# A change to a kernel

A Trainium2 kernel in raw Bass. Each change is traced through the code before it is run; then its result is given, and at the end why.

## The inputs

From the reference program:

~~~python
kernel_name = 'mk_flamingo_gated_d1_seqx_r4_5eb448'
~~~

The reference program's inputs, by name, type and shape:

~~~text
x: float32 [16, 128, 512]
ctx_2048: float32 [16, 128, 512]
g_xattn: float32 [1]
g_ffn: float32 [1]
L0_xattn_Wq: float32 [128, 128]
L0_xattn_bq: float32 [128]
L0_xattn_Wk: float32 [128, 128]
L0_xattn_bk: float32 [128]
L0_xattn_Wv: float32 [128, 128]
L0_xattn_bv: float32 [128]
L0_xattn_Wo: float32 [128, 128]
L0_xattn_bo: float32 [128]
L0_ffn_W_up: float32 [2048, 512]
L0_ffn_W_gate: float32 [2048, 512]
L0_ffn_W_down: float32 [512, 2048]
~~~

## The kernel

This version passes the check below. Parts that the changes do not touch are left out, as marked.

~~~python
import numpy as np
import concourse.bass as bass
from concourse import mybir
from contextlib import ExitStack
BATCH, CH, SEQ = 16, 128, 512
HEADS = 8
HD = CH // HEADS
EXPERT = 2048
P = 128
TT = SEQ // P
ET = EXPERT // P
GROUP = HEADS // 2
PAIR = 2
PAIRS = BATCH // PAIR
TILES = HEADS * TT
QUADS = TILES // GROUP
QK_SCALE = 16.0
SHIFT = QK_SCALE * QK_SCALE
XN_SCALE = 2048.0
HID_SCALE = 16.0
LAG = 6
SMALL = 5 * CH + 5
MAGIC = 1.5 * 2.0 ** 23
SHIFT_ROW = 96
LN_EPS = 1e-5
TERNARY_EPS = 1e-8
S_OT1, S_OBACK, S_WO, S_ROW1 = 3, 5, 7, 8
S_QPROJ, S_KPROJ, S_VPROJ, S_XT0, S_XT1, S_OT0, S_ROW0 = 11, 13, 15, 17, 19, 22, 25
W_ABS_AT = ((-2, 16), (0, 4), (1, 4))
W_SUM_AT = ((-1, 0), (0, 9), (1, 9))
W_SCALE_AT = ((-1, 1), (0, 10), (1, 10))
W_ROUND_AT = ((-1, 2), (0, 13), (1, 13))
W_QUANT_AT = ((-1, 8), (0, 18), (1, 18))
S_DOWN = 2
S_FFN = 22
def flamingo_block(nc, x, ctxt, attn_weights, rotary, wupT, wgateT, wdownT, out):
    f32, f16 = mybir.dt.float32, mybir.dt.float16
    ALU, ACT, AX = mybir.AluOpType, mybir.ActivationFunctionType, mybir.AxisListType
    ctx = ExitStack()
    with ctx:
        def sb(name, shape, dt=f32):
            return ctx.enter_context(nc.sbuf_tensor(name, shape, dt))
        def sem(name):
            return ctx.enter_context(nc.semaphore(name))
        arena = sb("arena", [P, 16384])
        stage_a = arena[:, 0:8192]
        stage_b = arena[:, 8192:16384]
        w_up = sb("w_up", [P, TT, EXPERT], f16)
        w_gate = sb("w_gate", [P, TT, EXPERT], f16)
        w_down = arena[:, 12288:16384].bitcast(f16).rearrange("p (t d) -> p t d", t=ET)
# ... lines 51 to 57 left out
        q_st = [sb(f"q_st{i}", [P, HEADS, SEQ], f16) for i in range(2)]
        k_st = [sb(f"k_st{i}", [P, HEADS, SEQ], f16) for i in range(2)]
# ... lines 60 to 64 left out
        cos_sb, sin_sb = tables[:, 0, :], tables[:, 1, :]
        qb, kb, rq, rk = (sb(n, [P, SEQ]) for n in ("qb", "kb", "rq", "rk"))
        q_hl, k_hl = sb("q_hl", [P, 2, SEQ], f16), sb("k_hl", [P, 2, SEQ], f16)
# ... lines 68 to 81 left out
        ones = sb("ones", [P, P])
# ... lines 83 to 88 left out
        half_neg = sb("half_neg", [P, 1])
        tgate = sb("tgate", [P, 2])
        bq16, bk16, tbo = sb("bq16", [P, 1]), sb("bk16", [P, 1]), sb("tbo", [P, 1])
        asum = sb("asum", [P, 3, 4])
        wscale = sb("wscale", [P, 3])
        wsum = sb("wsum", [P, 3])
        winv = sb("winv", [P, 3])
        magic = sb("magic", [P, 1])
        up_half = sb("up_half", [P, 1])
        yc1, yc2, y_coef = sb("yc1", [P, 1]), sb("yc2", [P, 1]), sb("y_coef", [P, 1])
        q_scr = nc.dram_tensor("q_scr", [2, P, SEQ], f16, kind="Internal").ap()
        k_scr = nc.dram_tensor("k_scr", [2, P, SEQ], f16, kind="Internal").ap()
        def bank(name):
            return ctx.enter_context(nc.psum_tensor(name, [P, 512], f32))
# ... lines 103 to 106 left out
        ff_ps = [bank("ff_ps0"), bank("ff_ps1")]
        misc16 = misc[:, :].bitcast(f16)
        consts_set, ident_set = sem("consts_set"), sem("ident_set")
        small_loaded, tables_loaded, dve_small = sem("small_loaded"), sem("tables_loaded"), sem("dve_small")
        rows_zero, v_ones = sem("rows_zero"), sem("v_ones")
        gate_tanh = sem("gate_tanh")
        up_loaded, gate_loaded, down_loaded = ([sem(f"{n}_loaded{c}") for c in range(4)] for n in ("up", "gate", "down"))
        w_loaded = [up_loaded, gate_loaded, down_loaded]
        abs_done, wsum_ready, wscale_done, winv_done = (sem(n) for n in ("abs_done", "wsum_ready", "wscale_done", "winv_done"))
        rounded, clipped_above, quant_done = sem("rounded"), sem("clipped_above"), sem("quant_done")
        xin_loaded = [sem("xin_loaded0"), sem("xin_loaded1")]
        cin_loaded = [sem("cin_loaded0"), sem("cin_loaded1")]
        xres_loaded = [sem("xres_loaded0"), sem("xres_loaded1")]
        bn1_done, mv1_done, ve1_done, rstd1_done, xn_done = (sem(n) for n in ("bn1_done", "mv1_done", "ve1_done", "rstd1_done", "xn_done"))
        q_ready, k_ready, v_ready = sem("q_ready"), sem("k_ready"), sem("v_ready")
        qb_done, kb_done, v_done = sem("qb_done"), sem("kb_done"), sem("v_done")
        rq_done, rk_done = sem("rq_done"), sem("rk_done")
        rope_q, rope_k = sem("rope_q"), sem("rope_k")
        qhi_done, khi_done, qlo_done, klo_done = (sem(n) for n in ("qhi_done", "khi_done", "qlo_done", "klo_done"))
        scr_written = sem("scr_written")
        st_loaded = [sem("st_loaded0"), sem("st_loaded1")]
# ... lines 128 to 139 left out
        def wait(eng, s, value, total=None):
            if isinstance(value, int):
                if total is not None:
                    value = min(value, total)
                if value <= 0:
                    return
            eng.wait_ge(s, value)
        def carry_wait(eng):
            eng.sem_inc(passed, 1)
        def exists(b, count=BATCH):
            return part[0] != "front" and (not isinstance(b, int) or 0 <= b < count)
        def front_of(b):
            return part[0] != "rest" and (not isinstance(b, int) or 0 <= b < BATCH)
        part = ["all"]
        def is_at(b, n):
            return isinstance(b, int) and b == n
        def stands_at(b, s, at):
            return part[0] != "front" and isinstance(b, int) and (b, s) == at
        def pairs(eng, iteration, last=PAIRS - 2):
            iteration(-1, 0)
            part[0] = "front"
            iteration(-1, 1)
            part[0] = "rest"
            iteration(-1, 1)
            part[0] = "all"
            for p in (0, 1):
                for e in range(PAIR):
                    iteration(p, e)
            with eng.Fori(2, last + 1) as p:
                for e in range(PAIR):
                    iteration(p, e)
            for p in range(last + 1, PAIRS + 2):
                for e in range(PAIR):
                    iteration(p, e)
        def up_gate_span(S):
            n = [min(max(16 * ET * k // (2 * TILES - 1 - S_FFN), 0), 16 * ET) for k in (S - S_FFN, S - S_FFN + 1)]
            return range(*n)
        def ffn_tile_at(S):
            done = [n // 16 for n in up_gate_span(S) if n % 16 == 15]
            return done[0] if done else None
        @block.tensor
        def _(pe):
            MM, TR = nc.tensor.matmul, nc.tensor.transpose
            def weight_sum(m):
                pe.wait_ge(consts_set, 2)
                pe.wait_ge(abs_done, 4 * (m + 1))
                if m:
                    pe.wait_ge(wscale_done, m)
                MM(ff_ps[0][:, 0:4], ones[:, :], asum[:, m, :], start=True, stop=True).then_inc(wsum_ready, 1)
            def iteration(p, e):
                b = PAIR * p + e
                for s in range(TILES):
                    S = TILES * e + s
                    if exists(b):
# ... lines 194 to 199 left out
                        MM(st_ps[s % 2][:, :], k_st[e][0:SHIFT_ROW + 1, h, P * j:P * j + P], q_st[e][0:SHIFT_ROW + 1, h, :],
                           start=True, stop=True).then_inc(st_ready, 1)
                    mb, m = (b, s + TILES - LAG) if s < LAG else (b + 1, s - LAG)
                    me = e if s < LAG else 1 - e
                    if exists(mb):
                        if m == 0 and (is_at(mb, 0) or is_at(mb, 1)):
                            pe.wait_ge(consts_set, 6)
                            pe.wait_ge(rows_zero, 4)
                        if m == 0:
                            wait(pe, st_loaded[me], 128 * (p + 2 if e else p + 1))
                        h, j = m // TT, m % TT
                        wait(pe, mx_done, TILES * mb + m - 1)
                        MM(mx_ps[m % 2][:, :], q_st[me][0:SHIFT_ROW, h, P * j:P * j + P],
                           k_st[me][0:SHIFT_ROW, h, :], start=True, stop=True).then_inc(mx_ready, 1)
                    if exists(p - 1, PAIRS):
                        for n in up_gate_span(S):
# ... lines 216 to 287 left out
                    if s == S_WO and exists(b - 1):
                        wait(pe, o_ch_done, b)
                        MM(misc[:, :], wo_sb, o_ch[:, :], start=True, stop=True).then_inc(wo_ready, 1)
                    if s == S_QPROJ and front_of(b + 2):
                        if is_at(b, -2):
                            pe.wait_ge(small_loaded, 16)
                        wait(pe, xn_done, b + 3)
                        wait(pe, attn_done, b)
                        wait(pe, max_row_done, 2 * b + 2, 2 * BATCH)
                        MM(misc[:, :], wq_sb, xin[e][:, :], start=True, stop=True).then_inc(q_ready, 1)
                    if s == S_KPROJ and front_of(b + 2):
                        wait(pe, cin_loaded[e], 16 * (p + 2))
                        wait(pe, qb_done, b + 3)
                        MM(misc[:, :], wk_sb, cin[e][:, :], start=True, stop=True).then_inc(k_ready, 1)
                    if s == S_VPROJ and exists(b + 1):
                        wait(pe, kb_done, b + 3, BATCH)
# ... lines 304 to 326 left out
        def _(act):
            def load_weights(m, src):
                stage = stage_b if m == 1 else stage_a
                for c in range(4):
                    act.dma_start(stage[:, 2048 * c:2048 * c + 2048], src[:, 2048 * c:2048 * c + 2048]).then_inc(w_loaded[m][c], 16)
            act.wait_ge(small_loaded, 16)
            nc.scalar.activation(tgate[:, :], gates, ACT.Tanh).then_inc(gate_tanh, 1)
            act.wait_ge(cin_loaded[0], 16)
            load_weights(0, wupT)
            def quarter(m, c):
                stage = stage_b if m == 1 else stage_a
                return stage[:, 2048 * c:2048 * c + 2048]
            def ternary_quarter(m, c):
                if m == 2:
                    return w_down[:, 4 * c:4 * c + 4, :].rearrange("p t d -> p (t d)")
                return (w_up, w_gate)[m][:, c, :]
            def abs_rows(m, c):
                act.wait_ge(w_loaded[m][c], 16)
                if m == 2:
                    act.wait_ge(quant_done, 16)
                nc.scalar.activation(ternary_quarter(m, c), quarter(m, c), ACT.Abs,
                                     accum_out=asum[:, m, c:c + 1]).then_inc(abs_done, 1)
            def round_quarter(m, c):
                act.wait_ge(winv_done, m + 1)
                act.wait_ge(abs_done, 4 * m + c + 1)
                nc.scalar.activation(quarter(m, c), quarter(m, c), ACT.Identity, bias=magic[:, :],
                                     scale=winv[:, m:m + 1]).then_inc(rounded, 1)
            def iteration(p, e):
                b = PAIR * p + e
                for s in range(TILES):
                    S = TILES * e + s
                    if exists(b):
                        wait(act, st_ready, TILES * b + s + 1)
                        if s % 4 == 0:
                            wait(act, pv_done, QUADS * b + s // 4 - 1)
# ... lines 362 to 386 left out
                    if s == S_QPROJ + 1 and front_of(b + 2):
                        wait(act, q_ready, b + 3)
                        wait(act, qlo_done, b + 2)
                        if is_at(b, -2):
                            act.wait_ge(dve_small, 1)
                        nc.scalar.activation(qb[:, :], misc[:, :], ACT.Identity, bias=bq16[:, :],
                                             scale=QK_SCALE).then_inc(qb_done, 1)
                    if s == S_KPROJ + 1 and front_of(b + 2):
                        wait(act, k_ready, b + 3)
                        wait(act, klo_done, b + 2)
                        nc.scalar.activation(kb[:, :], misc[:, :], ACT.Identity, bias=bk16[:, :],
                                             scale=QK_SCALE).then_inc(kb_done, 1)
                    t = ffn_tile_at(S - 1)
                    if t is not None and exists(p - 1, PAIRS):
                        wait(act, ug_ready, ET * (p - 1) + t + 1)
                        wait(act, hu_done, ET * (p - 1) + t - 1)
                        nc.scalar.activation(th[:, t % 2, :], ff_ps[t % 2][:, 0:256], ACT.Tanh,
                                             scale=up_half[:, :]).then_inc(tanh_done, 1)
                    for m in range(3):
                        for c in range(4):
                            if stands_at(b, s - c, W_ABS_AT[m]):
                                abs_rows(m, c)
                            if stands_at(b, s - c, W_ROUND_AT[m]):
                                round_quarter(m, c)
                    if stands_at(b, s, (-1, 6)):
                        act.wait_ge(st_loaded[1], 128)
                        load_weights(1, wgateT)
                    if stands_at(b, s, (0, 3)):
                        act.wait_ge(quant_done, 8)
                        load_weights(2, wdownT)
            pairs(act, iteration)
        @block.vector
        def _(dve):
            V = nc.vector
            V.memset(magic[:, :], MAGIC)
            dve.wait_ge(small_loaded, 16)
            V.tensor_scalar(bq16[:, :], biases[:, 0:1], QK_SCALE, None, ALU.mult)
            V.tensor_scalar(bk16[:, :], biases[:, 1:2], QK_SCALE, None, ALU.mult).then_inc(dve_small, 1)
            dve.wait_ge(gate_tanh, 1)
            V.tensor_scalar(tbo[:, :], biases[:, 2:3], tgate[:, 0:1], None, ALU.mult).then_inc(dve_small, 1)
            def weight_scale(m):
                dve.wait_ge(wsum_ready, m + 1)
                V.reduce_sum(wsum[:, m:m + 1], ff_ps[0][:, 0:4], axis=AX.X).then_inc(wscale_done, 1)
                dve.wait_ge(wscale_done, m + 1)
                V.tensor_scalar(wscale[:, m:m + 1], wsum[:, m:m + 1], 1.0 / (EXPERT * SEQ), TERNARY_EPS,
                                ALU.mult, ALU.add).then_inc(dve_small, 1)
                dve.wait_ge(dve_small, 2 + m + 1)
                V.reciprocal(winv[:, m:m + 1], wscale[:, m:m + 1]).then_inc(winv_done, 1)
            def quantise(m, c):
                src = [stage_a, stage_b, stage_a][m][:, 1024 * c:1024 * c + 1024]
                if m < 2:
                    dst = [w_up, w_gate][m][:, c // 2, 1024 * (c % 2):1024 * (c % 2) + 1024]
                else:
                    dst = w_down[:, 2 * c:2 * c + 2, :].rearrange("p t d -> p (t d)")
                dve.wait_ge(rounded, 4 * m + c // 2 + 1)
                V.tensor_scalar(dst, src, MAGIC + 1.0, MAGIC, ALU.min, ALU.subtract).then_inc(clipped_above, 1)
                dve.wait_ge(clipped_above, 8 * m + c + 1)
                V.tensor_scalar(dst, dst, -1.0, None, ALU.max).then_inc(quant_done, 1)
            def ffn_constants():
                V.tensor_scalar(up_half[:, :], wscale[:, 0:1], 0.5 / XN_SCALE, None, ALU.mult)
                V.tensor_tensor(yc1[:, :], wscale[:, 0:1], wscale[:, 1:2], ALU.mult).then_inc(dve_small, 1)
                dve.wait_ge(dve_small, 6)
                V.tensor_tensor(yc2[:, :], yc1[:, :], wscale[:, 2:3], ALU.mult).then_inc(dve_small, 1)
                dve.wait_ge(dve_small, 7)
                V.tensor_scalar(y_coef[:, :], yc2[:, :], tgate[:, 1:2], 0.5 * HID_SCALE, ALU.mult,
                                ALU.mult).then_inc(dve_small, 1)
                dve.wait_ge(dve_small, 8)
            swap = [(i + HD // 2) % HD + HD * (i // HD) for i in range(32)]
            def iteration(p, e):
                b = PAIR * p + e
                for s in range(TILES):
                    S = TILES * e + s
# ... lines 459 to 464 left out
                    if (s == LAG - 1 and exists(b)) or (s == LAG + 15 and exists(b + 1)):
# ... lines 466 to 468 left out
                        V.tensor_scalar(max16[:, 16 * half:16 * half + 16], maxima[:, 16 * half:16 * half + 16],
                                        1.0 / SHIFT, None, ALU.mult).then_inc(max16_done, 1)
                    if (s == S_ROW1 + 1 and exists(b)) or (s == S_ROW0 + 1 and exists(b + 1)):
                        rb, half = (b, 1) if s == S_ROW1 + 1 else (b + 1, 0)
                        wait(dve, maxT_ready, 2 * rb + half + 1)
                        wait(dve, row_loaded[half], 16 * rb)
                        V.tensor_copy(max_row[half][:, :], misc16[0:16, 0:P]).then_inc(max_row_done, 1)
                    if s == 1 and front_of(b + 2):
                        wait(dve, xin_loaded[e], 16 * (p + 2))
                        wait(dve, ve1_done, b + 2)
                        V.bn_stats(stats1[:, :], xin[e][:, :]).then_inc(bn1_done, 1)
                        wait(dve, bn1_done, b + 3)
                        carry_wait(dve)
                        V.bn_aggr(mv1[:, :], stats1[:, :]).then_inc(mv1_done, 1)
                    if s == 4 and front_of(b + 2):
                        wait(dve, rstd1_done, b + 3)
                        V.tensor_scalar(xin[e][:, :], xin[e][:, :], mv1[:, 0:1], rstd1[:, :], ALU.subtract,
                                        ALU.mult).then_inc(xn_done, 1)
                    if stands_at(b, s, (-2, 5)):
                        for t in (q_st[0], k_st[0], q_st[1], k_st[1]):
                            V.memset(t[64:SHIFT_ROW, :, :].rearrange("p h t -> p (h t)").bitcast(f32),
                                     0.0).then_inc(rows_zero, 1)
                    if (s == S_OT1 + 1 and exists(b - 1)) or (s == S_OT0 + 1 and exists(b)):
                        ob, g = (b - 1, 1) if s == S_OT1 + 1 else (b, 0)
                        wait(dve, oT_ready, 2 * ob + g + 1)
# ... lines 494 to 520 left out
                    if s == S_QPROJ + 2 and front_of(b + 2):
                        wait(dve, qb_done, b + 3)
                        wait(dve, rope_q, 3 * (b + 2))
                        carry_wait(dve)
                        V.stream_shuffle(rq[:, :], qb[:, :], swap).then_inc(rq_done, 1)
                    if s == S_KPROJ + 2 and front_of(b + 2):
                        wait(dve, kb_done, b + 3)
                        wait(dve, rope_k, 3 * (b + 2))
                        carry_wait(dve)
                        V.stream_shuffle(rk[:, :], kb[:, :], swap).then_inc(rk_done, 1)
                    if s == S_VPROJ + 1 and exists(b + 1):
                        wait(dve, v_ready, b + 2)
                        wait(dve, pv_done, QUADS * b)
                        V.tensor_tensor(v_sb[1 - e][:, :, :, 0:HD],
                                        misc[:, :].rearrange("p (t h c) -> p t h c", t=TT, c=HD),
                                        bv_sb.rearrange("p (h c) -> p h c", c=HD).unsqueeze(1)
                                        .to_broadcast([P, TT, HEADS, HD]), ALU.add).then_inc(v_done, 1)
                    if s == 18 and front_of(b + 2):
                        wait(dve, rope_q, 3 * (b + 3))
                        wait(dve, scr_written, 32 * (b + 2))
                        V.tensor_copy(q_hl[:, 0, :], qb[:, :]).then_inc(qhi_done, 1)
                    if s == 21 and front_of(b + 2):
                        wait(dve, rope_k, 3 * (b + 3))
                        V.tensor_copy(k_hl[:, 0, :], kb[:, :]).then_inc(khi_done, 1)
                    t = ffn_tile_at(S - 1)
                    if t is not None and exists(p - 1, PAIRS):
                        n = ET * (p - 1) + t
                        wait(dve, tanh_done, n + 1)
                        wait(dve, hb_done, n)
                        V.scalar_tensor_tensor(out=hu, in0=th[:, t % 2, :], scalar=1.0,
                                               in1=ff_ps[t % 2][:, 0:256], op0=ALU.add, op1=ALU.mult).then_inc(hu_done, 1)
                        wait(dve, hu_done, n + 1)
                        wait(dve, hlo_done, n - 1)
# ... lines 554 to 559 left out
                    if e == 0 and s in (S_DOWN + 8, S_DOWN + 16) and exists(p - 2, PAIRS):
# ... lines 561 to 564 left out
                        V.scalar_tensor_tensor(out=y_out[:, i, :], in0=ff_ps[i][:, :], scalar=y_coef[:, :],
                                               in1=x1_res[:, i, :], op0=ALU.mult, op1=ALU.add).then_inc(y_done, 1)
                    for m in range(3):
                        if stands_at(b, s, W_SCALE_AT[m]):
                            weight_scale(m)
                            if m == 2:
                                ffn_constants()
                        for c in range(8):
                            if stands_at(b, s - c, W_QUANT_AT[m]):
                                quantise(m, c)
            pairs(dve, iteration)
        @block.gpsimd
        def _(pool):
            G = nc.gpsimd
            G.memset(half_neg[:, :], -0.5).then_inc(consts_set, 1)
            def constants():
                G.memset(ones[:, :], 1.0).then_inc(consts_set, 1)
                G.memset(ident[:, :], 0.0).then_inc(ident_set, 1)
                G.memset(ident16[:, :], 0.0).then_inc(ident_set, 1)
                pool.wait_ge(ident_set, 2)
                for t in (ident, ident16):
                    G.affine_select(out=t[:, :], in_=t[:, :], compare_op=ALU.not_equal, fill=1.0, base=0,
                                    pattern=[[-1, P]], channel_multiplier=1).then_inc(consts_set, 1)
                for i in range(2):
                    pool.wait_ge(consts_set, 4 + i)
                    G.memset(k_st[i][SHIFT_ROW:SHIFT_ROW + 1, :, :], -SHIFT).then_inc(consts_set, 1)
                pool.wait_ge(consts_set, 6)
                for i in range(2):
                    G.memset(v_sb[i][:, :, :, HD:2 * HD], 1.0).then_inc(v_ones, 1)
            def iteration(p, e):
                b = PAIR * p + e
                for s in range(TILES):
                    S = TILES * e + s
                    if s == 1 and front_of(b + 2):
                        wait(pool, mv1_done, b + 3)
                        wait(pool, rstd1_done, b + 2)
                        carry_wait(pool)
                        G.tensor_scalar(ve1[:, :], mv1[:, 1:2], LN_EPS, None, ALU.add).then_inc(ve1_done, 1)
                        wait(pool, ve1_done, b + 3)
                        wait(pool, xn_done, b + 2)
                        G.tensor_tensor(rstd1[:, :], ve1[:, :], half_neg[:, :], ALU.pow).then_inc(rstd1_done, 1)
                    if stands_at(b, s, (-2, 2)):
                        constants()
                    if s == S_WO + 3 and exists(b - 1):
                        wait(pool, mv2_done, b)
                        carry_wait(pool)
                        G.tensor_scalar(ve2[:, :], mv2[:, 1:2], LN_EPS, None, ALU.add).then_inc(rstd2_step, 1)
                        wait(pool, rstd2_step, 3 * (b - 1) + 1)
                        G.tensor_tensor(rstd2[:, :], ve2[:, :], half_neg[:, :], ALU.pow).then_inc(rstd2_step, 1)
                        wait(pool, rstd2_step, 3 * (b - 1) + 2)
                        wait(pool, xn2_done, b - 1)
                        carry_wait(pool)
                        G.tensor_scalar(rstd2s[:, :], rstd2[:, :], XN_SCALE, None, ALU.mult).then_inc(rstd2_step, 1)
                    if s == S_WO + 5 and exists(b - 1):
                        wait(pool, xhi_done, b)
                        G.tensor_tensor(x_hl[1 - e][:, 1, :], xn2[:, :], x_hl[1 - e][:, 0, :],
                                        ALU.subtract).then_inc(xlo_done, 1)
                    for s0, src, turned, turned_done, steps in ((15, qb, rq, rq_done, rope_q), (18, kb, rk, rk_done, rope_k)):
                        if s == s0 and front_of(b + 2):
                            wait(pool, turned_done, b + 3)
                            if is_at(b, -2):
                                pool.wait_ge(tables_loaded, 16)
                            G.tensor_tensor(src[:, :], src[:, :], cos_sb, ALU.mult).then_inc(steps, 1)
                        if s == s0 + 1 and front_of(b + 2):
                            G.tensor_tensor(turned[:, :], turned[:, :], sin_sb, ALU.mult).then_inc(steps, 1)
                        if s == s0 + 2 and front_of(b + 2):
                            wait(pool, steps, 3 * (b + 2) + 2)
                            G.tensor_tensor(src[:, :], src[:, :], turned[:, :], ALU.add).then_inc(steps, 1)
                    if s == 21 and front_of(b + 2):
                        wait(pool, qhi_done, b + 3)
                        G.tensor_tensor(q_hl[:, 1, :], qb[:, :], q_hl[:, 0, :], ALU.subtract).then_inc(qlo_done, 1)
                    if s == 22 and front_of(b + 2):
                        wait(pool, khi_done, b + 3)
                        G.tensor_tensor(k_hl[:, 1, :], kb[:, :], k_hl[:, 0, :], ALU.subtract).then_inc(klo_done, 1)
                    t = ffn_tile_at(S - 1)
                    if t is not None and exists(p - 1, PAIRS):
                        wait(pool, hhi_done, ET * (p - 1) + t + 1)
                        G.tensor_tensor(hid[:, t, 1, :], hb[:, t % 2, :], hid[:, t, 0, :],
                                        ALU.subtract).then_inc(hlo_done, 1)
# ... lines 644 to 646 left out
            def wait(eng, s, value, total=None):
                if isinstance(value, int):
                    if total is not None:
                        value = min(value, total)
                    if value <= 0:
                        return
                eng.wait_ge(s, value)
                if not isinstance(value, int):
                    carry_wait(eng)
            def row(t, b):
                if isinstance(b, int):
                    return t[b, :, :]
                return t[bass.ds(sp.snap(b), 1), :, :].rearrange("a c t -> (a c) t")
# ... lines 660 to 665 left out
            def iteration(p, e):
                b = PAIR * p + e
                x_now = row(x, b) if exists(b) else None
                x_next, c_next = (row(x, b + 3), row(ctxt, b + 3)) if exists(b + 3) else (None, None)
                outs = [row(out, PAIR * (p - 2) + i) for i in range(PAIR)] if e == 0 and exists(p - 2, PAIRS) else None
                if exists(b):
                    wait(sp, x1_done, b - 1)
                    sp.dma_start(xres[e][:, :], x_now).then_inc(xres_loaded[e], 16)
                if exists(b + 3):
                    wait(sp, q_ready, b + 2)
                    sp.dma_start(xin[1 - e][:, :], x_next).then_inc(xin_loaded[1 - e], 16)
                if e == 0 and exists(p - 2, PAIRS):
                    wait(sp, y_done, 2 * (p - 2) + 1)
                    sp.dma_start(outs[0], y_out[:, 0, :]).then_inc(out_written[0], 16)
                if exists(b):
                    wait(sp, max_row_done, 2 * b + 2)
                    wait(sp, st_ready, TILES * (b - 1))
                    sp.dma_start(q_st[e][SHIFT_ROW:SHIFT_ROW + 1, GROUP:HEADS, :].rearrange("p h (a t) -> p (h a) t", a=TT),
                                 max_row[1][:, :]).then_inc(row_loaded[1], 16)
                if e == 0 and exists(p - 2, PAIRS):
                    wait(sp, y_done, 2 * (p - 2) + 2)
                    sp.dma_start(outs[1], y_out[:, 1, :]).then_inc(out_written[1], 16)
                if exists(b + 3):
                    wait(sp, v_ready, b + 2)
                    sp.dma_start(cin[1 - e][:, :], c_next).then_inc(cin_loaded[1 - e], 16)
                if e == 0 and exists(p - 1, PAIRS):
                    wait(sp, x1_done, 2 * p)
                    wait(sp, y_done, 2 * (p - 1))
                    if is_at(p, 1):
                        sp.wait_ge(quant_done, 24)
                    sp.dma_start(x1_res, x1[:, :, :]).then_inc(x1_moved, 16)
                if exists(b + 1):
                    wait(sp, max_row_done, 2 * (b + 1) + 1)
                    sp.dma_start(q_st[1 - e][SHIFT_ROW:SHIFT_ROW + 1, 0:GROUP, :].rearrange("p h (a t) -> p (h a) t", a=TT),
                                 max_row[0][:, :]).then_inc(row_loaded[0], 16)
                if front_of(b + 2):
                    wait(sp, st_loaded[1 - e], 128 * (p + 2 if e else p + 1))
                    wait(sp, qlo_done, b + 3)
                    sp.dma_start(q_scr.rearrange("l p t -> p l t"), q_hl[:, :, :]).then_inc(scr_written, 16)
                    wait(sp, klo_done, b + 3)
                    sp.dma_start(k_scr.rearrange("l p t -> p l t"), k_hl[:, :, :]).then_inc(scr_written, 16)
                    wait(sp, st_ready, TILES * (b + 1))
                    wait(sp, scr_written, 32 * (b + 3))
                    for l in range(2):
                        for r in range(2):
                            qr, kr = 32 * r + 16 * l, 32 * l + 16 * r
                            sp.dma_start(q_st[e][qr:qr + HD, :, :],
                                         q_scr[l, :, :].rearrange("(h c) t -> c h t", c=HD)).then_inc(st_loaded[e], 16)
                            sp.dma_start(k_st[e][kr:kr + HD, :, :],
                                         k_scr[l, :, :].rearrange("(h c) t -> c h t", c=HD)).then_inc(st_loaded[e], 16)
# ... lines 716 to 718 left out
def _tables():
    inv = (np.float32(1.0) / np.float32(10000.0) ** (np.arange(0, HD, 2, dtype=np.float32) / np.float32(HD))).astype(np.float32)
    f = np.arange(SEQ, dtype=np.float32)[:, None] * inv[None, :]
    f = np.concatenate([f, f], axis=-1).astype(np.float32)
    sign = np.where(np.arange(HD) < HD // 2, np.float32(-1.0), np.float32(1.0))
    cos = np.tile(np.cos(f).T, (HEADS, 1)).astype(np.float32)
    sin = np.tile((np.sin(f) * sign[None, :]).T, (HEADS, 1)).astype(np.float32)
    return np.ascontiguousarray(np.stack([cos, sin], axis=1))
def kernel(x, ctx_2048, g_xattn, g_ffn, L0_xattn_Wq, L0_xattn_bq, L0_xattn_Wk, L0_xattn_bk, L0_xattn_Wv,
# ... lines 728 to 731 left out
    def tiles(w):
        w = a(w).T
        return np.ascontiguousarray(w.reshape(w.shape[0] // P, P, w.shape[1]).transpose(1, 0, 2)).reshape(P, -1)
    def columns(v, n):
        return np.broadcast_to(a(v)[None, :], (P, n))
# ... lines 737 to 746 left out
    for name, v in ins.items():
        v = np.ascontiguousarray(v)
        arrays[f"in_{name}"] = v
        args.append(nc.dram_tensor(f"in_{name}", v.shape, mybir.dt.from_np(v.dtype), kind="ExternalInput").ap())
    out = nc.dram_tensor("out_0", (BATCH, CH, SEQ), mybir.dt.float32, kind="ExternalOutput").ap()
# ... lines 752 to 755 left out
~~~

## The check

Each version is built for the chip and then run in the instruction-level simulator with its race detector on. The run must end, and the outputs must be finite and agree with the reference within bounds. A version can fail by a data race, a semaphore race, a deadlock, NaN or inf, wrong values, a read of memory that it has not written, or a refusal by the build. The simulator fills memory that was never written with NaN and refuses most reads of bytes that still belong to an earlier tile. The race detector takes semaphore waits and drains, with what follows from them, as order. Queue order serves between TensorE's matmuls and transposes, except in the row-tile case below; on another engine it does not order a compute instruction's write after an earlier compute instruction's read, whatever the distance. It also counts as data races, when nothing orders them, two engines on one PSUM bank and 32-partition quadrant, reads included; two matmuls from different row tiles of one tiling mode into one bank and quadrant; and two Pool instructions in which different Q7 cores both read or both write the same 16 partitions, the cores being counted from each operand's start partition. A wait on an engine's compute instruction covers its earlier compute instructions. Most reads of SBUF or PSUM bytes last written under another tensor's name are refused, padding included.

## Change 1, to the kernel above

~~~diff
--- before.py
+++ after.py
@@ -26,11 +26,12 @@
 TERNARY_EPS = 1e-8
 S_OT1, S_OBACK, S_WO, S_ROW1 = 3, 5, 7, 8
 S_QPROJ, S_KPROJ, S_VPROJ, S_XT0, S_XT1, S_OT0, S_ROW0 = 11, 13, 15, 17, 19, 22, 25
-W_ABS_AT = ((-2, 16), (0, 4), (1, 4))
-W_SUM_AT = ((-1, 0), (0, 9), (1, 9))
-W_SCALE_AT = ((-1, 1), (0, 10), (1, 10))
-W_ROUND_AT = ((-1, 2), (0, 13), (1, 13))
-W_QUANT_AT = ((-1, 8), (0, 18), (1, 18))
+W_ABS_AT = (("project", -1, 20, 1), ("rest", -1, 12, 2), ("all", 1, 0, 1))
+W_SUM_AT = (("project", -1, 28), ("rest", -1, 28), ("all", 1, 9))
+W_SCALE_AT = (("project", -1, 29), ("rest", -1, 29), ("all", 1, 10))
+W_ROUND_AT = (("project", -1, 30, 0), ("all", 0, 2, 1), ("all", 1, 11, 1))
+W_CLIP_AT = (("rest", -1, 1, 1), ("all", 0, 4, 1), ("all", 1, 13, 1))
+W_LOAD_AT = (None, ("rest", -1, 5), ("all", 0, 1))
 S_DOWN = 2
 S_FFN = 22
 def flamingo_block(nc, x, ctxt, attn_weights, rotary, wupT, wgateT, wdownT, out):
@@ -89,11 +90,11 @@
         half_neg = sb("half_neg", [P, 1])
         tgate = sb("tgate", [P, 2])
         bq16, bk16, tbo = sb("bq16", [P, 1]), sb("bk16", [P, 1]), sb("tbo", [P, 1])
-        asum = sb("asum", [P, 3, 4])
+        asum = sb("asum", [P, 3, 8])
         wscale = sb("wscale", [P, 3])
         wsum = sb("wsum", [P, 3])
         winv = sb("winv", [P, 3])
-        magic = sb("magic", [P, 1])
+        neg_magic = sb("neg_magic", [P, 1])
         up_half = sb("up_half", [P, 1])
         yc1, yc2, y_coef = sb("yc1", [P, 1]), sb("yc2", [P, 1]), sb("y_coef", [P, 1])
         q_scr = nc.dram_tensor("q_scr", [2, P, SEQ], f16, kind="Internal").ap()
@@ -108,12 +109,12 @@
         misc16 = misc[:, :].bitcast(f16)
         consts_set, ident_set = sem("consts_set"), sem("ident_set")
         small_loaded, tables_loaded, dve_small = sem("small_loaded"), sem("tables_loaded"), sem("dve_small")
-        rows_zero, v_ones = sem("rows_zero"), sem("v_ones")
+        rows_zero, rows_zero_pool, v_ones = sem("rows_zero"), sem("rows_zero_pool"), sem("v_ones")
         gate_tanh = sem("gate_tanh")
         up_loaded, gate_loaded, down_loaded = ([sem(f"{n}_loaded{c}") for c in range(4)] for n in ("up", "gate", "down"))
         w_loaded = [up_loaded, gate_loaded, down_loaded]
         abs_done, wsum_ready, wscale_done, winv_done = (sem(n) for n in ("abs_done", "wsum_ready", "wscale_done", "winv_done"))
-        rounded, clipped_above, quant_done = sem("rounded"), sem("clipped_above"), sem("quant_done")
+        rounded, quant_done = sem("rounded"), sem("quant_done")
         xin_loaded = [sem("xin_loaded0"), sem("xin_loaded1")]
         cin_loaded = [sem("cin_loaded0"), sem("cin_loaded1")]
         xres_loaded = [sem("xres_loaded0"), sem("xres_loaded1")]
@@ -147,20 +148,23 @@
         def carry_wait(eng):
             eng.sem_inc(passed, 1)
         def exists(b, count=BATCH):
-            return part[0] != "front" and (not isinstance(b, int) or 0 <= b < count)
+            return part[0] in ("rest", "all") and (not isinstance(b, int) or 0 <= b < count)
+        def norm_of(b):
+            return part[0] in ("norm", "all") and (not isinstance(b, int) or 0 <= b < BATCH)
         def front_of(b):
-            return part[0] != "rest" and (not isinstance(b, int) or 0 <= b < BATCH)
+            return part[0] in ("project", "all") and (not isinstance(b, int) or 0 <= b < BATCH)
         part = ["all"]
         def is_at(b, n):
             return isinstance(b, int) and b == n
         def stands_at(b, s, at):
-            return part[0] != "front" and isinstance(b, int) and (b, s) == at
+            return isinstance(b, int) and (part[0], b, s) == at
+        def eighths_at(b, s, at):
+            where, b0, s0, every = at
+            return [c for c in range(8) if stands_at(b, s, (where, b0, s0 + every * c))]
         def pairs(eng, iteration, last=PAIRS - 2):
-            iteration(-1, 0)
-            part[0] = "front"
-            iteration(-1, 1)
-            part[0] = "rest"
-            iteration(-1, 1)
+            for first, e in (("rest", 0), ("norm", 0), ("norm", 1), ("project", 0), ("project", 1), ("rest", 1)):
+                part[0] = first
+                iteration(-1, e)
             part[0] = "all"
             for p in (0, 1):
                 for e in range(PAIR):
@@ -177,15 +181,21 @@
         def ffn_tile_at(S):
             done = [n // 16 for n in up_gate_span(S) if n % 16 == 15]
             return done[0] if done else None
+        def staged_eighth(m, c):
+            return (stage_a, stage_b, stage_a)[m][:, 1024 * c:1024 * c + 1024]
+        def ternary_eighth(m, c):
+            if m == 2:
+                return w_down[:, 2 * c:2 * c + 2, :].rearrange("p t d -> p (t d)")
+            return (w_up, w_gate)[m][:, c // 2, 1024 * (c % 2):1024 * (c % 2) + 1024]
         @block.tensor
         def _(pe):
             MM, TR = nc.tensor.matmul, nc.tensor.transpose
             def weight_sum(m):
                 pe.wait_ge(consts_set, 2)
-                pe.wait_ge(abs_done, 4 * (m + 1))
+                pe.wait_ge(abs_done, 8 * (m + 1))
                 if m:
                     pe.wait_ge(wscale_done, m)
-                MM(ff_ps[0][:, 0:4], ones[:, :], asum[:, m, :], start=True, stop=True).then_inc(wsum_ready, 1)
+                MM(ff_ps[0][:, 0:8], ones[:, :], asum[:, m, :], start=True, stop=True).then_inc(wsum_ready, 1)
             def iteration(p, e):
                 b = PAIR * p + e
                 for s in range(TILES):
@@ -204,7 +214,8 @@
                     if exists(mb):
                         if m == 0 and (is_at(mb, 0) or is_at(mb, 1)):
                             pe.wait_ge(consts_set, 6)
-                            pe.wait_ge(rows_zero, 4)
+                            pe.wait_ge(rows_zero, 2)
+                            pe.wait_ge(rows_zero_pool, 2)
                         if m == 0:
                             wait(pe, st_loaded[me], 128 * (p + 2 if e else p + 1))
                         h, j = m // TT, m % TT
@@ -292,6 +303,8 @@
                         if is_at(b, -2):
                             pe.wait_ge(small_loaded, 16)
                         wait(pe, xn_done, b + 3)
+                        if is_at(b, -1):
+                            pe.wait_ge(kb_done, 1)
                         wait(pe, attn_done, b)
                         wait(pe, max_row_done, 2 * b + 2, 2 * BATCH)
                         MM(misc[:, :], wq_sb, xin[e][:, :], start=True, stop=True).then_inc(q_ready, 1)
@@ -333,24 +346,17 @@
             nc.scalar.activation(tgate[:, :], gates, ACT.Tanh).then_inc(gate_tanh, 1)
             act.wait_ge(cin_loaded[0], 16)
             load_weights(0, wupT)
-            def quarter(m, c):
-                stage = stage_b if m == 1 else stage_a
-                return stage[:, 2048 * c:2048 * c + 2048]
-            def ternary_quarter(m, c):
-                if m == 2:
-                    return w_down[:, 4 * c:4 * c + 4, :].rearrange("p t d -> p (t d)")
-                return (w_up, w_gate)[m][:, c, :]
             def abs_rows(m, c):
-                act.wait_ge(w_loaded[m][c], 16)
+                act.wait_ge(w_loaded[m][c // 2], 16)
                 if m == 2:
                     act.wait_ge(quant_done, 16)
-                nc.scalar.activation(ternary_quarter(m, c), quarter(m, c), ACT.Abs,
+                nc.scalar.activation(ternary_eighth(m, c), staged_eighth(m, c), ACT.Abs,
                                      accum_out=asum[:, m, c:c + 1]).then_inc(abs_done, 1)
-            def round_quarter(m, c):
-                act.wait_ge(winv_done, m + 1)
-                act.wait_ge(abs_done, 4 * m + c + 1)
-                nc.scalar.activation(quarter(m, c), quarter(m, c), ACT.Identity, bias=magic[:, :],
-                                     scale=winv[:, m:m + 1]).then_inc(rounded, 1)
+            def clip(m, c):
+                act.wait_ge(rounded, 8 * m + c + 1)
+                act.wait_ge(abs_done, 8 * m + c + 1)
+                nc.scalar.activation(ternary_eighth(m, c), staged_eighth(m, c), ACT.Sign,
+                                     bias=neg_magic[:, :]).then_inc(quant_done, 1)
             def iteration(p, e):
                 b = PAIR * p + e
                 for s in range(TILES):
@@ -388,7 +394,7 @@
                         wait(act, q_ready, b + 3)
                         wait(act, qlo_done, b + 2)
                         if is_at(b, -2):
-                            act.wait_ge(dve_small, 1)
+                            act.wait_ge(dve_small, 2)
                         nc.scalar.activation(qb[:, :], misc[:, :], ACT.Identity, bias=bq16[:, :],
                                              scale=QK_SCALE).then_inc(qb_done, 1)
                     if s == S_KPROJ + 1 and front_of(b + 2):
@@ -403,22 +409,21 @@
                         nc.scalar.activation(th[:, t % 2, :], ff_ps[t % 2][:, 0:256], ACT.Tanh,
                                              scale=up_half[:, :]).then_inc(tanh_done, 1)
                     for m in range(3):
-                        for c in range(4):
-                            if stands_at(b, s - c, W_ABS_AT[m]):
-                                abs_rows(m, c)
-                            if stands_at(b, s - c, W_ROUND_AT[m]):
-                                round_quarter(m, c)
-                    if stands_at(b, s, (-1, 6)):
-                        act.wait_ge(st_loaded[1], 128)
+                        for c in eighths_at(b, s, W_ABS_AT[m]):
+                            abs_rows(m, c)
+                        for c in eighths_at(b, s, W_CLIP_AT[m]):
+                            clip(m, c)
+                    if stands_at(b, s, W_LOAD_AT[1]):
+                        act.wait_ge(st_loaded[0], 128)
                         load_weights(1, wgateT)
-                    if stands_at(b, s, (0, 3)):
+                    if stands_at(b, s, W_LOAD_AT[2]):
                         act.wait_ge(quant_done, 8)
                         load_weights(2, wdownT)
             pairs(act, iteration)
         @block.vector
         def _(dve):
             V = nc.vector
-            V.memset(magic[:, :], MAGIC)
+            V.memset(neg_magic[:, :], -MAGIC).then_inc(dve_small, 1)
             dve.wait_ge(small_loaded, 16)
             V.tensor_scalar(bq16[:, :], biases[:, 0:1], QK_SCALE, None, ALU.mult)
             V.tensor_scalar(bk16[:, :], biases[:, 1:2], QK_SCALE, None, ALU.mult).then_inc(dve_small, 1)
@@ -426,31 +431,26 @@
             V.tensor_scalar(tbo[:, :], biases[:, 2:3], tgate[:, 0:1], None, ALU.mult).then_inc(dve_small, 1)
             def weight_scale(m):
                 dve.wait_ge(wsum_ready, m + 1)
-                V.reduce_sum(wsum[:, m:m + 1], ff_ps[0][:, 0:4], axis=AX.X).then_inc(wscale_done, 1)
+                V.reduce_sum(wsum[:, m:m + 1], ff_ps[0][:, 0:8], axis=AX.X).then_inc(wscale_done, 1)
                 dve.wait_ge(wscale_done, m + 1)
                 V.tensor_scalar(wscale[:, m:m + 1], wsum[:, m:m + 1], 1.0 / (EXPERT * SEQ), TERNARY_EPS,
                                 ALU.mult, ALU.add).then_inc(dve_small, 1)
-                dve.wait_ge(dve_small, 2 + m + 1)
+                dve.wait_ge(dve_small, 3 + m + 1)
                 V.reciprocal(winv[:, m:m + 1], wscale[:, m:m + 1]).then_inc(winv_done, 1)
-            def quantise(m, c):
-                src = [stage_a, stage_b, stage_a][m][:, 1024 * c:1024 * c + 1024]
-                if m < 2:
-                    dst = [w_up, w_gate][m][:, c // 2, 1024 * (c % 2):1024 * (c % 2) + 1024]
-                else:
-                    dst = w_down[:, 2 * c:2 * c + 2, :].rearrange("p t d -> p (t d)")
-                dve.wait_ge(rounded, 4 * m + c // 2 + 1)
-                V.tensor_scalar(dst, src, MAGIC + 1.0, MAGIC, ALU.min, ALU.subtract).then_inc(clipped_above, 1)
-                dve.wait_ge(clipped_above, 8 * m + c + 1)
-                V.tensor_scalar(dst, dst, -1.0, None, ALU.max).then_inc(quant_done, 1)
+            def round_eighth(m, c):
+                dve.wait_ge(winv_done, m + 1)
+                dve.wait_ge(abs_done, 8 * m + c + 1)
+                V.tensor_scalar(staged_eighth(m, c), staged_eighth(m, c), winv[:, m:m + 1], MAGIC, ALU.mult,
+                                ALU.add).then_inc(rounded, 1)
             def ffn_constants():
                 V.tensor_scalar(up_half[:, :], wscale[:, 0:1], 0.5 / XN_SCALE, None, ALU.mult)
                 V.tensor_tensor(yc1[:, :], wscale[:, 0:1], wscale[:, 1:2], ALU.mult).then_inc(dve_small, 1)
-                dve.wait_ge(dve_small, 6)
+                dve.wait_ge(dve_small, 7)
                 V.tensor_tensor(yc2[:, :], yc1[:, :], wscale[:, 2:3], ALU.mult).then_inc(dve_small, 1)
-                dve.wait_ge(dve_small, 7)
+                dve.wait_ge(dve_small, 8)
                 V.tensor_scalar(y_coef[:, :], yc2[:, :], tgate[:, 1:2], 0.5 * HID_SCALE, ALU.mult,
                                 ALU.mult).then_inc(dve_small, 1)
-                dve.wait_ge(dve_small, 8)
+                dve.wait_ge(dve_small, 9)
             swap = [(i + HD // 2) % HD + HD * (i // HD) for i in range(32)]
             def iteration(p, e):
                 b = PAIR * p + e
@@ -473,21 +473,17 @@
                         wait(dve, maxT_ready, 2 * rb + half + 1)
                         wait(dve, row_loaded[half], 16 * rb)
                         V.tensor_copy(max_row[half][:, :], misc16[0:16, 0:P]).then_inc(max_row_done, 1)
-                    if s == 1 and front_of(b + 2):
+                    if s == 1 and norm_of(b + 2):
                         wait(dve, xin_loaded[e], 16 * (p + 2))
                         wait(dve, ve1_done, b + 2)
                         V.bn_stats(stats1[:, :], xin[e][:, :]).then_inc(bn1_done, 1)
                         wait(dve, bn1_done, b + 3)
                         carry_wait(dve)
                         V.bn_aggr(mv1[:, :], stats1[:, :]).then_inc(mv1_done, 1)
-                    if s == 4 and front_of(b + 2):
+                    if s == 4 and norm_of(b + 2):
                         wait(dve, rstd1_done, b + 3)
                         V.tensor_scalar(xin[e][:, :], xin[e][:, :], mv1[:, 0:1], rstd1[:, :], ALU.subtract,
                                         ALU.mult).then_inc(xn_done, 1)
-                    if stands_at(b, s, (-2, 5)):
-                        for t in (q_st[0], k_st[0], q_st[1], k_st[1]):
-                            V.memset(t[64:SHIFT_ROW, :, :].rearrange("p h t -> p (h t)").bitcast(f32),
-                                     0.0).then_inc(rows_zero, 1)
                     if (s == S_OT1 + 1 and exists(b - 1)) or (s == S_OT0 + 1 and exists(b)):
                         ob, g = (b - 1, 1) if s == S_OT1 + 1 else (b, 0)
                         wait(dve, oT_ready, 2 * ob + g + 1)
@@ -528,6 +524,10 @@
                         wait(dve, rope_k, 3 * (b + 2))
                         carry_wait(dve)
                         V.stream_shuffle(rk[:, :], kb[:, :], swap).then_inc(rk_done, 1)
+                    if stands_at(b, s, ("project", -2, 23)):
+                        for t in (q_st[0], k_st[0]):
+                            V.memset(t[64:SHIFT_ROW, :, :].rearrange("p h t -> p (h t)").bitcast(f32),
+                                     0.0).then_inc(rows_zero, 1)
                     if s == S_VPROJ + 1 and exists(b + 1):
                         wait(dve, v_ready, b + 2)
                         wait(dve, pv_done, QUADS * b)
@@ -535,13 +535,31 @@
                                         misc[:, :].rearrange("p (t h c) -> p t h c", t=TT, c=HD),
                                         bv_sb.rearrange("p (h c) -> p h c", c=HD).unsqueeze(1)
                                         .to_broadcast([P, TT, HEADS, HD]), ALU.add).then_inc(v_done, 1)
+                    on_dve = is_at(b, -2) or is_at(b, -1)
+                    for s0, src, turned, turned_done, steps in ((17, qb, rq, rq_done, rope_q), (20, kb, rk, rk_done, rope_k)):
+                        if s == s0 and on_dve and front_of(b + 2):
+                            wait(dve, turned_done, b + 3)
+                            if is_at(b, -2):
+                                dve.wait_ge(tables_loaded, 16)
+                            V.tensor_tensor(src[:, :], src[:, :], cos_sb, ALU.mult).then_inc(steps, 1)
+                            V.tensor_tensor(turned[:, :], turned[:, :], sin_sb, ALU.mult).then_inc(steps, 1)
+                            wait(dve, steps, 3 * (b + 2) + 2)
+                            V.tensor_tensor(src[:, :], src[:, :], turned[:, :], ALU.add).then_inc(steps, 1)
                     if s == 18 and front_of(b + 2):
                         wait(dve, rope_q, 3 * (b + 3))
                         wait(dve, scr_written, 32 * (b + 2))
                         V.tensor_copy(q_hl[:, 0, :], qb[:, :]).then_inc(qhi_done, 1)
+                        if on_dve:
+                            wait(dve, qhi_done, b + 3)
+                            V.tensor_tensor(q_hl[:, 1, :], qb[:, :], q_hl[:, 0, :],
+                                            ALU.subtract).then_inc(qlo_done, 1)
                     if s == 21 and front_of(b + 2):
                         wait(dve, rope_k, 3 * (b + 3))
                         V.tensor_copy(k_hl[:, 0, :], kb[:, :]).then_inc(khi_done, 1)
+                        if on_dve:
+                            wait(dve, khi_done, b + 3)
+                            V.tensor_tensor(k_hl[:, 1, :], kb[:, :], k_hl[:, 0, :],
+                                            ALU.subtract).then_inc(klo_done, 1)
                     t = ffn_tile_at(S - 1)
                     if t is not None and exists(p - 1, PAIRS):
                         n = ET * (p - 1) + t
@@ -569,9 +587,8 @@
                             weight_scale(m)
                             if m == 2:
                                 ffn_constants()
-                        for c in range(8):
-                            if stands_at(b, s - c, W_QUANT_AT[m]):
-                                quantise(m, c)
+                        for c in eighths_at(b, s, W_ROUND_AT[m]):
+                            round_eighth(m, c)
             pairs(dve, iteration)
         @block.gpsimd
         def _(pool):
@@ -591,11 +608,16 @@
                 pool.wait_ge(consts_set, 6)
                 for i in range(2):
                     G.memset(v_sb[i][:, :, :, HD:2 * HD], 1.0).then_inc(v_ones, 1)
+                for i, t in enumerate((q_st[1], k_st[1])):
+                    if i:
+                        pool.wait_ge(rows_zero_pool, 1)
+                    G.memset(t[64:SHIFT_ROW, :, :].rearrange("p h t -> p (h t)").bitcast(f32),
+                             0.0).then_inc(rows_zero_pool, 1)
             def iteration(p, e):
                 b = PAIR * p + e
                 for s in range(TILES):
                     S = TILES * e + s
-                    if s == 1 and front_of(b + 2):
+                    if s == 1 and norm_of(b + 2):
                         wait(pool, mv1_done, b + 3)
                         wait(pool, rstd1_done, b + 2)
                         carry_wait(pool)
@@ -603,7 +625,7 @@
                         wait(pool, ve1_done, b + 3)
                         wait(pool, xn_done, b + 2)
                         G.tensor_tensor(rstd1[:, :], ve1[:, :], half_neg[:, :], ALU.pow).then_inc(rstd1_done, 1)
-                    if stands_at(b, s, (-2, 2)):
+                    if stands_at(b, s, ("norm", -1, 5)):
                         constants()
                     if s == S_WO + 3 and exists(b - 1):
                         wait(pool, mv2_done, b)
@@ -619,21 +641,20 @@
                         wait(pool, xhi_done, b)
                         G.tensor_tensor(x_hl[1 - e][:, 1, :], xn2[:, :], x_hl[1 - e][:, 0, :],
                                         ALU.subtract).then_inc(xlo_done, 1)
+                    later_front = front_of(b + 2) and not (is_at(b, -2) or is_at(b, -1))
                     for s0, src, turned, turned_done, steps in ((15, qb, rq, rq_done, rope_q), (18, kb, rk, rk_done, rope_k)):
-                        if s == s0 and front_of(b + 2):
+                        if s == s0 and later_front:
                             wait(pool, turned_done, b + 3)
-                            if is_at(b, -2):
-                                pool.wait_ge(tables_loaded, 16)
                             G.tensor_tensor(src[:, :], src[:, :], cos_sb, ALU.mult).then_inc(steps, 1)
-                        if s == s0 + 1 and front_of(b + 2):
+                        if s == s0 + 1 and later_front:
                             G.tensor_tensor(turned[:, :], turned[:, :], sin_sb, ALU.mult).then_inc(steps, 1)
-                        if s == s0 + 2 and front_of(b + 2):
+                        if s == s0 + 2 and later_front:
                             wait(pool, steps, 3 * (b + 2) + 2)
                             G.tensor_tensor(src[:, :], src[:, :], turned[:, :], ALU.add).then_inc(steps, 1)
-                    if s == 21 and front_of(b + 2):
+                    if s == 21 and later_front:
                         wait(pool, qhi_done, b + 3)
                         G.tensor_tensor(q_hl[:, 1, :], qb[:, :], q_hl[:, 0, :], ALU.subtract).then_inc(qlo_done, 1)
-                    if s == 22 and front_of(b + 2):
+                    if s == 22 and later_front:
                         wait(pool, khi_done, b + 3)
                         G.tensor_tensor(k_hl[:, 1, :], kb[:, :], k_hl[:, 0, :], ALU.subtract).then_inc(klo_done, 1)
                     t = ffn_tile_at(S - 1)
~~~

### Trace

1. The hunks, in order.
- Schedule tuples now name a part; `W_CLIP_AT` and `W_LOAD_AT` replace `W_QUANT_AT`.
- `asum` grows to [P, 3, 8]; `magic` becomes `neg_magic`.
- Semaphore `rows_zero_pool` is added, `clipped_above` is dropped.
- `exists`, `norm_of`, `front_of`, `stands_at`, `eighths_at`, `pairs`: the prologue becomes rest(-2), norm(-2), norm(-1), project(-2), project(-1), rest(-1), counted in b.
- `staged_eighth`, `ternary_eighth`; `weight_sum` waits `abs_done` 8(m+1) and writes `ff_ps[0][:, 0:8]`.
- TensorE waits `rows_zero` 2 and `rows_zero_pool` 2, and `kb_done` 1 before the Q projection at b = -1.
- ScalarE: Abs by eighths, `clip` with Sign, `dve_small` 2, moved weight loads, `st_loaded[0]`.
- VectorE: `dve_small` counts shift by one, `round_eighth`, norm steps under `norm_of`, zero rows of buffer 0, rotary and low halves for b = -2, -1.
- Pool: zero rows of `q_st[1]`, `k_st[1]` at the end of `constants`; rotary only under `later_front`.

2. Do the `dve_small` counts agree? Increments in VectorE order: `neg_magic` 1, `bk16` 2, `tbo` 3, `wscale` 4, 5, 6, `yc1` 7, `yc2` 8, `y_coef` 9. The waits `3 + m + 1` give 4, 5, 6, then 7, 8, 9 follow. ScalarE's wait for 2 at project(-2) covers `bq16`, `bk16` and `neg_magic`, long before the first `clip`. Waits on `dve_small` in the omitted lines cannot be seen.

3. Does the new prologue stall? rest(-2): the sync queue loads `xin[1]` and `cin[1]`, with `q_ready` 0 and `v_ready` 0 skipped. norm(-2): `bn1_done` 1, `mv1_done` 1, Pool `ve1_done` 1, `rstd1_done` 1, `xn_done` 1. norm(-1): VectorE waits `xin_loaded[1]` 16 and `ve1_done` 1, both reachable. Its `bn_aggr` rewrites `mv1` after `wait(dve, bn1_done, b + 3)` = 2, which covers the earlier VectorE read of `mv1`. Pool rewrites `rstd1` after `xn_done` 1. `constants()` then runs at norm(-1), s = 5. Every wait has an earlier producer.

4. `misc` in the project parts. b = -2: Q matmul, ScalarE read (`qb_done` 1), K matmul after `qb_done` 1, ScalarE read (`kb_done` 1). b = -1: the Q matmul overwrites `misc` after `pe.wait_ge(kb_done, 1)`. The K matmul waits `qb_done` 2, and the V projection at rest(-1) waits `kb_done` 2. The bank has one user at a time in the printed lines.

5. Rotary on VectorE. At b = -2, s = 17, `wait(dve, turned_done, b + 3)` = 1 orders the shuffle's read of `qb` and write of `rq` before both multiplies. `tables_loaded` 16 came along with the move. `steps` 2 precedes the add, and `rope_q` 3 precedes the copy at s = 18. `qhi_done` 1 precedes the subtract. At b = -1 the values are 2, 5, 6, 2, and `scr_written` 32 frees `q_hl` and `k_hl`. ScalarE rewrites `qb` after `qlo_done` 1 and `kb` after `klo_done` 1. The k side at s = 20, 21 mirrors this.

6. Two engines now increment `rope_q`, `rope_k`, `qlo_done`, `klo_done`: can different increments meet one wait? Pool's first `rope_q` increment, at b = 0, follows `rq_done` 3, from a shuffle that itself waited `rope_q` 6. Pool's first `qlo_done` increment follows `qhi_done` 3, a VectorE instruction later than both VectorE subtracts, so the wait covers them. The increments form one sequence.

7. The weight chain. m = 0: Abs at project(-1), s = 20 to 27, each after `w_loaded[0][c // 2]`; sum at 28 after `abs_done` 8; scale at 29; all eight rounds at 30, since `every` is 0; clips at rest(-1), s = 1 to 8. m = 1: load at rest(-1) s = 5, Abs at s = 12 to 26, sum 28, scale 29, rounds at b = 0, s = 2 to 9, clips at s = 4 to 11. m = 2: the load into `stage_a` waits `quant_done` 8; Abs writes `w_down`, the upper half of `stage_b`, after `quant_done` 16; rounds at b = 1, s = 11 to 18, clips at s = 13 to 20, and `quant_done` ends at 24 as the sync queue expects. The in-place round waits `abs_done` 8m + c + 1, and `clip` waits `rounded` and `abs_done` at the same count. All eight `asum` columns are written before the sum. The `W_SUM_AT` call and any other alias of `stage_b` lie in omitted lines, so the change to `st_loaded[0]` is not judged.

8. Values of `clip`. The stage holds MAGIC + n with n an integer, the bias removes MAGIC exactly in fp32, and the sign of n equals n clipped to [-1, 1] provided Sign of zero is zero. The Trainium skill does not say what that special result is; this stays a later and smaller question.

9. VectorE zero rows. They cover partitions 64 to 95 of buffer 0. The staging DMAs write `qr`, `kr` in 0, 16, 32, 48 for 16 rows, so partitions 0 to 63, and the shift row is 96. TensorE waits `rows_zero` 2 before the first read. The bytes are disjoint and the read is covered.

10. Pool zero rows and their neighbours. The check counts a race when different Q7 cores of two Pool instructions write the same 16 partitions, with cores counted from each operand's start partition. The preceding instructions are `G.memset(v_sb[i][:, :, :, HD:2 * HD], 1.0).then_inc(v_ones, 1)`. `v_sb` spans 128 partitions, since VectorE fills it from `misc[:, :]` with a [P, TT, HEADS, HD] broadcast. There cores 4 and 5 write partitions 64 to 79 and 80 to 95. The new memset on `q_st[1][64:SHIFT_ROW]` starts at partition 64, so cores 0 and 1 write those same partitions.

11. Does anything order them? For i = 0 the guard `if i:` skips the only wait in the new loop. The last Pool wait is `pool.wait_ge(consts_set, 6)`, which stands before both `v_sb` memsets. Pool never waits on `v_ones` in `constants`. The Trainium skill, "GPSIMD Engine Reference", warns that consecutive Pool instructions are no barrier between the cores: a core starts the next instruction while others still write. The existing waits mark each earlier change of start partition: `consts_set` 4 before the memset at partition 96, and 6 before the return to partition 0. The change from 0 to 64 has none. `pool.wait_ge(rows_zero_pool, 1)` orders only the second new memset, whose core mapping equals the first's. So the `q_st[1]` memset and the `v_sb` memsets are an unordered pair.

12. After the block. Pool's next instruction writes `ve1` on all partitions at b = 0, s = 1, after `mv1_done` 3. An order behind `rows_zero_pool` 2 would run through TensorE's wait and VectorE's handling of the maxima, which is in omitted lines; it comes later than step 11 in any case.

13. Weighing. Counts, prologue waits, `misc`, the rotary move and the weight chain close on printed lines. The pair in step 11 lacks an ordering wait on every schedule and is issued in norm(-1), before any weight is clipped or any score formed. It therefore ranks ahead of the Sign question and the unseen `stage_b` aliases. The run is expected to stop on a data race between the Pool memsets of `v_sb` and `q_st[1]` on partitions 64 to 95.

Verdict before the run: it fails with a data race (chance of passing: 8 in 100).

### Result

The version failed with a data race.

~~~text
RaceCondition: Serialization hazard (Pool instruction with Q7 core 4 writing SBUF partitions 64-79 then Pool instruction with Q7 core 0 writing SBUF partitions 64-79): the earlier instruction is Pool instruction #19 and engine Pool is only synchronized with Pool instructions through #17 when the current instruction issues; two Q7 cores both reading, or both writing, the same 16 SBUF partitions at the same time can corrupt data and hang the Pool engine (seen on trn2 hardware). Make the Pool engine wait for the earlier instruction's completion before it issues the current one.
Earlier instruction:
I-6944 :  PL Memset out=[dt.float32@v_sb1_set+16:[[1024, 128], [32, 32], [1, 16]]] mode=Const constant=1065353216  update:S[v_ones]++1
Current instruction:
I-6945 :  PL Memset out=[dt.float32@q_st1_set+131072:[[2048, 32], [1, 2048]]] mode=Const constant=0  update:S[rows_zero_pool]++1
~~~

## Trying a fix

Step 11 found this fault: instruction #19 is the second `v_sb` memset, on `v_sb1_set`, and the current one clears `q_st1_set` from partition 64. Pool is synchronized only through #17. A repair is to make Pool wait for `v_ones` 2 before the first row memset.

~~~diff
--- before.py
+++ after.py
@@ -609,4 +609,5 @@
                 for i in range(2):
                     G.memset(v_sb[i][:, :, :, HD:2 * HD], 1.0).then_inc(v_ones, 1)
+                pool.wait_ge(v_ones, 2)
                 for i, t in enumerate((q_st[1], k_st[1])):
                     if i:
~~~

Both `v_sb` memsets increment `v_ones` before the new wait, so it is reachable and orders both pairs. The later return to partition 0 is likely covered: TensorE waits for `rows_zero_pool` 2 before the V projection, VectorE waits for `v_ready` 1, and Pool then waits for `mv1_done` 3. The remaining risk is a hidden fault in an alias of `stage_b` or in Sign of zero; neither outweighs the closed race. Chance of passing: 84 in 100.

The patched version passed the check.

The run confirms that the wait on `v_ones` 2 closes the reported race and that no other fault shows without a further Pool wait after `constants()`; the patched version was not run on a chip. The wait is a real completion wait and cures the fault. It gives up only the overlap between the `v_sb` memsets and the first row memset. The forecast's order through the V projection rests in part on left-out lines. No other printed place needs mending.

## Why change 1 failed

The deciding rule, cores counted from each operand's start partition, comes from the check. The Trainium skill, "GPSIMD Engine Reference", adds that consecutive Pool instructions are no barrier between cores. In the passing kernel the `v_sb` memsets ended `constants()` and VectorE zeroed these rows. On trn2, two Q7 cores both reading or both writing the same 16 partitions at once have been seen to corrupt data and hang the engine; whether they meet here depends on timing.

The trace in hindsight. Step 11 decided it, on the core count of step 10. Steps 2, 7 and 12 stopped at left-out lines. The patched version leaves the Sign clip, the `dve_small` counts and `st_loaded[0]` unchanged and passes, which settles those doubts for the simulator only. The doubt of step 12 is settled in the same way: the patched version has no Pool wait on `rows_zero_pool` 2, and the check found no race at Pool's next instruction.

To carry over. When an instruction is added to the Pool queue, compare its operands' start partition with those of the Pool instructions before and after it. Where the starts differ, so that different cores would both read or both write the same 16 partitions, look for an order that reaches Pool from the completion of the earlier instruction or of a Pool compute instruction issued after it, by Pool's own wait or an explicit drain or through other engines, including on the first trip of a loop whose wait is guarded.
